# A change to a kernel

A Trainium2 kernel in raw Bass. Each change is traced through the code before it is run; then its result is given, and at the end why.

## The inputs

From the reference program:

~~~python
kernel_name = 'mk_gps_d1_gnn_r16_641b1f'
~~~

The reference program's inputs, by name, type and shape:

~~~text
x: float32 [3125, 256]
src: int32 [50000]
dst: int32 [50000]
L0_gnn_w1: float32 [256, 256]
L0_gnn_b1: float32 [256]
L0_gnn_w2: float32 [256, 256]
L0_gnn_b2: float32 [256]
L0_mix_Wqkv: float32 [768, 256]
L0_mix_bqkv: float32 [768]
L0_mix_Wproj: float32 [256, 256]
L0_mix_bproj: float32 [256]
L0_mix_temperature: float32 [1, 8, 1, 1]
L0_ffn_gate_w: float32 [256, 16]
L0_ffn_gate_b: float32 [16]
L0_ffn_w1: float32 [16, 256, 512]
L0_ffn_b1: float32 [16, 512]
L0_ffn_w2: float32 [16, 512, 256]
L0_ffn_b2: float32 [16, 256]
L0_ffn_gamma: float32 [256]
L0_ffn_beta: float32 [256]
~~~

## The kernel

This version passes the check below. Parts that the changes do not touch are left out, as marked.

~~~python
import numpy as np
import concourse.bass as bass
from concourse import mybir
from contextlib import ExitStack
F32 = mybir.dt.float32
F16 = mybir.dt.float16
BF16 = mybir.dt.bfloat16
I32 = mybir.dt.int32
I16 = mybir.dt.int16
U32 = mybir.dt.uint32
ALU = mybir.AluOpType
ACT = mybir.ActivationFunctionType
AX = mybir.AxisListType
N, D, E = 3125, 256, 50000
P, T = 125, 25
G = 5
EC = E // P
SLOT = 128
EARLY = 160
PER = 10
RING = 10
FRONT_ACT = (2, 5, 8, 11, 14)
COUNT_TILES = (2, 3, 4)
KEY_ACT = (1, 3, 5, 7, 9)
NB = T
NQ = 416
GB = 8
SETS = 3
NBATCH = NQ // GB
H, DH = 8, 32
CH = 2 * P
CHUNKS = T // 2 + 1
HALVES = 2 * CHUNKS
# ... lines 34 to 40 stand in the diff
LN_EPS = 1e-5
assert NQ * SLOT >= E + NB * (SLOT - 1) - SLOT + 1 and NT * SLOT > 2 * N + NX * (SLOT - 1) - SLOT
class Region:
    def __init__(self, tensor, start=0, end=None):
        self.tensor, self.at, self.end = tensor, start, end
    def take(self, shape, dt=F32, parts=128):
        size = int(np.prod(shape))
        words = size if dt in (F32, I32, U32) else (size + 1) // 2
        view = self.tensor[0:parts, self.at:self.at + words]
        self.at += words
        assert self.end is None or self.at <= self.end, (self.at, self.end)
        if dt is not F32:
            view = view.bitcast(dt)
        if len(shape) == 2:
            view = view.rearrange("p (a b) -> p a b", a=shape[0])
        if len(shape) == 3:
            view = view.rearrange("p (a b c) -> p a b c", a=shape[0], b=shape[1])
        return view
class Chain:
    def __init__(self, eng, sem):
        self.eng, self.sem, self.base, self.n = eng, sem, 0, 0
    def add(self, ins):
        ins.then_inc(self.sem, 1)
        self.n += 1
    def wait(self):
        self.eng.wait_ge(self.sem, self.base + self.n)
    def enter(self, i, first, per):
        self.start, self.per = self.base + self.n, per
        self.base, self.n = self.start + (i - first) * per, 0
    def leave(self, rounds):
        assert self.n == self.per, (self.n, self.per)
        self.base, self.n = self.start + rounds * self.per, 0
class Semaphores:
    def __init__(self, sem):
# ... lines 75 to 153 left out
        self.sel_mm = sem("sel_mm")
        self.q_pairs_ok = sem("q_pairs_ok")
        self.y_ld_mm = sem("y_ld_mm")
        self.y_mm = sem("y_mm")
        self.mix_ok = sem("mix_ok")
        self.proj_mm = sem("proj_mm")
        self.x_ok = sem("x_ok")
        self.nodeT_mm = sem("nodeT_mm")
        self.nodeT_ok = sem("nodeT_ok")
        self.b1_mm = sem("b1_mm")
        self.act_route_ok = sem("act_route_ok")
        self.f1_mm = sem("f1_mm")
        self.h2_ok = sem("h2_ok")
        self.f2_mm = sem("f2_mm")
        self.x2_add = sem("x2_add")
        self.ln2_stats = sem("ln2_stats")
        self.ln2_root = sem("ln2_root")
        self.xn2_ok = sem("xn2_ok")
        self.xn2T_mm = sem("xn2T_mm")
        self.xn2T_ok = sem("xn2T_ok")
        self.gate_mm = sem("gate_mm")
        self.gate_ok = sem("gate_ok")
        self.pool_route_ok = sem("pool_route_ok")
        self.route_rows_ok = sem("route_rows_ok")
        self.route_mm = sem("route_mm")
        self.tok_hot_ok = sem("tok_hot_ok")
        self.tok_ok = sem("tok_ok")
        self.tokT_mm = sem("tokT_mm")
        self.tokT_ok = sem("tokT_ok")
        self.ffn1_mm = sem("ffn1_mm")
        self.w1_ok = sem("w1_ok")
        self.relu_ok = sem("relu_ok")
# ... lines 186 to 191 stand in the diff
        self.fin_gamma = sem("fin_gamma")
        self.fin_shift = sem("fin_shift")
        self.fin_ok = sem("fin_ok")
        self.fin_ok_too = sem("fin_ok_too")
        self.stored = sem("stored")
def windows(ap, shifts, step):
    dims = list(ap.ap)
    return bass.AP(ap.tensor, ap.offset, [dims[0], [step, shifts], *dims[1:]])
def program(nc, x, src, dst, gnn_w1, gnn_b1, gnn_w2, gnn_b2, Wqkv, bqkv, Wproj, bproj, temperature,
            gate_w, gate_b, ffn_w1, ffn_b1, ffn_w2, ffn_b2, gamma, beta, out):
    ctx = ExitStack()
    with ctx:
        def sb(name, words):
            return ctx.enter_context(nc.sbuf_tensor(name, [128, words], F32))
        def sem(name):
            return ctx.enter_context(nc.semaphore(name))
        x_buf = sb("x_buf", T * D)
        node_buf = sb("node_buf", T * D)
        big = sb("big", NX * 2048)
        mid = sb("mid", 4352)
        const = Region(sb("const", 3288), 0, 3288)
        x_sb = x_buf[0:P, :].rearrange("p (t c) -> p t c", t=T)
        node = node_buf[0:P, :].rearrange("p (t c) -> p t c", t=T)
        ident = const.take([128])
        ident_h = const.take([128], BF16)
        iota_q = const.take([NQ], F16)
        iota_r = const.take([128], F16)
        iota_x = const.take([NX])
        tri = const.take([P], parts=P)
        tri_in = const.take([NB], parts=NB)
        ones = const.take([P])
        head_mask = const.take([4])
# ... lines 224 to 230 left out
        stats = const.take([T, 6], parts=P)
        mv = const.take([T, 2], parts=P)
        rstd = const.take([T], parts=P)
# ... lines 234 to 246 left out
        weight = const.take([T, 2], parts=P)
        nodeT = Region(const.tensor, edges_at, edges_at + 3 * NQ).take([2, 2, P])
        c = Region(const.tensor, edges_at, edges_at + 3 * NQ)
        tok_gather = c.take([NT], I32)
        tok_scatter = c.take([NT], I32)
        tok_expert = c.take([NT], I32, parts=1)
# ... lines 253 to 259 left out
        past_x = c.take([NT], parts=NX)
# ... lines 261 to 265 left out
        unused = c.take([NT])
        out_row = c.take([NT])
        trash = c.take([NT // 2, 2])
# ... lines 269 to 273 left out
        wqkvT = m.take([2, 3 * D])
        wprojT = m.take([2, D])
        bias_bc = m.take([4 * D], parts=P)
        bqkv_bc, b2_bc = bias_bc[:, 0:3 * D], bias_bc[:, 3 * D:4 * D]
        bsum_bc = m.take([D], parts=P)
        m = Region(mid, 4 * D, 10 * D)
        sel_f = m.take([4, 128])
        selT = m.take([4, 128])
        a_neg = m.take([2, 128])
        m = Region(mid, 4 * D, 4352)
        xn2 = m.take([2, G, D], parts=P)
        xn2T = m.take([2, 2, P])
        b1_rows = m.take([128], parts=NX * 4)
        m = Region(mid, 0, 4352)
        hot_x = m.take([NX, 2 * T], parts=P)
        run_x = m.take([NX, 2 * T], parts=P)
        hot_qx = m.take([2 * T, NT], F16, parts=P)
        m = Region(node_buf, 0, T * D)
        hot_rx = m.take([2 * T, 128], F16, parts=P)
        val_qx = m.take([2 * T, 2, NT], F16, parts=P)
        m = Region(mid, 0, 4352)
        tok_rows = m.take([4, D])
        tokT = m.take([2, 2, 128])
        w1_turn = [m.take([2 * FF])]
        hidT = m.take([2, 4, 128])
        y_rows = m.take([2, D])
        m = Region(node_buf, 0, T * D)
        b2_x = m.take([NX, D])
        gamma_bc = m.take([D], parts=P)
        beta_bc = m.take([D], parts=P)
        w1_turn.append(m.take([2 * FF]))
        experts = big[:, :].rearrange("p (e n) -> p e n", e=NX)
        m = Region(big, 0, NX * 2048)
# ... lines 307 to 312 stand in the diff
        src_i = b.take([EC], I32, parts=P)
        dst_i = b.take([EC], I32, parts=P)
        loc_f = b.take([EC], parts=P)
        bkt_h = b.take([EC], F16, parts=P)
        pos = b.take([EC], parts=P)
        slot_q = b.take([EC], parts=P)
        slot_r = b.take([EC], parts=P)
        val_dst = b.take([EC], parts=P)
        pow_loc = b.take([EC], parts=P)
        cnt = b.take([NB], parts=P)
        n_tiles = b.take([NB], parts=P)
        incl = b.take([NB], parts=P)
        off = b.take([NB], parts=P)
        n_col = b.take([1], parts=NB)
        ends = b.take([1], parts=NB)
        shift = b.take([T], parts=P)
        late_qkv = Region(big, (T - 7) * 3 * D, T * 3 * D)
        bucket_hot = late_qkv.take([NB, EC], F16, parts=P)
        sorting = b.at
        count_out = b.take([G, EC], F16, parts=P)
        selw_at = b.at
        selw = b.take([512])
        after = b.at
        b.at = sorting
        col_hot = [(b.take([NQ], BF16, parts=P), b.take([128], F16, parts=P)) for _ in range(RING)]
        col_gap = [b.take([128], F16, parts=P) for _ in range(2)]
        past_end = b.take([NQ], parts=NB)
        neg_slot_r = src_i.bitcast(F32)
        neg_val = dst_i.bitcast(F32)
        slot_bits, slot_low, slot_exp, slot_odd, slot_high = [big[:, sorting + NQ * k:sorting + NQ * (k + 1)].bitcast(I32)
                                                              for k in range(5)]
        slot_pair = big[:, sorting + NQ * 5:sorting + NQ * 6]
        b.at = sort_end = max(after, b.at)
# ... lines 346 to 358 left out
        hot_src = big[:, 0:SETS * GB * 3 * D].rearrange("p (a k c) -> p a k c", a=SETS, k=GB)[:, :, :, 2 * D:2 * D + 128]
        kv = b.take([2, 4, 128])
        kv_lin = b.take([2, 128])
        kv_diag = b.take([2, 128])
        gram = b.take([2, 128])
        k_total = b.take([2])
        v_total = b.take([2])
        head_block = b.take([128])
        den_const = b.take([128], BF16, parts=1)
        den_ones = b.take([CH], BF16, parts=1)
        bucket_pack = b.take([NQ // 4], parts=1)
        bucket_words = b.take([NQ // 4], I32, parts=1)
        q_lin = b.take([2, CH])
        q_sq = b.take([2, CH])
        den_terms = b.take([2, CH])
        den_rcp = b.take([2, CH])
        assert b.at <= sort_end
        b = Region(big, features, NX * 2048)
        pairs = b.take([H, 512], parts=P)
        kd = b.take([2, H, 48], parts=P)
        k_v_rows = b.take([2, 2, 257], parts=P)
        k_sq = b.take([2, 128], parts=P)
        b.at = features
        q_pairs = b.take([2, 4, CH])
        q_row = b.take([2, D], parts=P)
        q_rest = b.take([2, D], parts=P)
        q_parts = b.take([2, H, 3 * DH], BF16, parts=P)
        qT = b.take([2, 4 * CH], BF16, parts=96)
        mixT = b.take([2, CH])
        kvT = big[:, features:features + 1024].rearrange("p (a n) -> p a n", a=2)
        bank = [ctx.enter_context(nc.psum_tensor(f"bank{i}", [128, 512], F32)) for i in range(8)]
        def bview(i, a, c, parts=128, at=0):
            return bank[i][0:parts, at:at + a * c].rearrange("p (a c) -> p a c", a=a)
# ... lines 392 to 397 stand in the diff
        v_sum_ps = [bank[2][:, 385:386], bank[3][:, 385:386]]
        agg_ps = [bank[4 + k // 2][:, 256 * (k % 2):256 * (k % 2) + 256] for k in range(4)]
        q_partsT_ps = bank[7][0:96, :].bitcast(BF16).rearrange("p (h j n) -> p h j n", h=4, j=2)
        iota_ps = bank[7][:, 0:NQ // 2].bitcast(F16)
        msg_rows = nc.dram_tensor("msg_rows", (N, D), F32).ap()
        xn2_rows = nc.dram_tensor("xn2_rows", (N, D), F32).ap()
        moe_rows = nc.dram_tensor("moe_rows", (2 * N + 2 * SLOT, D), F32).ap()
        tiled = lambda rows: rows.rearrange("(p t) c -> p t c", t=T)
        s = Semaphores(sem)
        m_out = [sem(f"m_out{j}") for j in range(G)]
        msgs_in = [sem(f"msgs_in{k}") for k in range(SETS * GB // 2)]
        tok_in = [sem(f"tok_in{k}") for k in range(4)]
        xn2_out = [sem(f"xn2_out{k}") for k in range(2)]
        y_out = [sem(f"y_out{k}") for k in range(2)]
        fin_in = [sem(f"fin_in{g}") for g in range(T // G)]
        block = ctx.enter_context(nc.Block())
        def key_tiles(eng, tile):
            tile(0, 0)
            with eng.Fori(0, (T - 3) // 2) as i:
                tile(i * 2 + 1, 1)
                tile(i * 2 + 2, 0)
            tile(T - 2, 1)
            tile(T - 1, 0)
        def group_turns(eng, group):
            group(0, 0)
            with eng.Fori(0, (T // G - 1) // 2) as i:
                group(i * 2 + 1, 1)
                group(i * 2 + 2, 0)
        def at(t, tiles):
            return isinstance(t, int) and t in tiles
        def batch_set(n, trips=None):
            if trips is None:
                return n, n % SETS, n // SETS + 1
# ... lines 431 to 444 left out
        def _(sp):
# ... lines 446 to 491 left out
            for k in range(2):
                sp.wait_ge(y_out[k], 16 * (NT // 2))
            for g in range(T // G):
                rows = slice(G * g, G * g + G)
                for view, dram in ((pick0, moe_rows[0:N]), (pick1, moe_rows[N:2 * N]), (own, xn2_rows)):
                    for lo, hi in ((0, 112), (112, P)):
                        sp.dma_start(view[lo:hi, rows, :], tiled(dram)[lo:hi, rows, :]).then_inc(fin_in[g], 16)
            for g in range(T // G):
                rows = slice(G * g, G * g + G)
                sp.wait_ge(s.fin_ok, (G - len(VECTOR_ADDS)) * (g + 1))
                sp.wait_ge(s.fin_ok_too, len(VECTOR_ADDS) * (g + 1))
                for lo, hi in ((0, 112), (112, P)):
                    sp.dma_start(tiled(out)[lo:hi, rows, :], pick0[lo:hi, rows, :]).then_inc(s.stored, 16)
            sp.wait_ge(s.stored, 32 * (T // G))
        @block.gpsimd
        def _(pool):
# ... lines 508 to 510 left out
            zero(ident)
# ... lines 512 to 523 left out
            pool.affine_select(out=ident, in_=ident, compare_op=ALU.not_equal, fill=1.0, base=0,
# ... lines 525 to 536 left out
            pool.tensor_copy(ident_h, ident).then_inc(s.consts, 1)
# ... lines 538 to 611 left out
            pool.iota(trash, [[0, NT // 2], [SLOT, 2]], base=3 * N - MID, channel_multiplier=1,
# ... lines 613 to 618 left out
            pool.tensor_tensor(val_qx[:, :, 1, :], hot_qx, tok_pick.rearrange("p t k -> p (t k)").unsqueeze(2).broadcast_to([P, 2 * T, NT]),
# ... lines 620 to 631 left out
            for n in range(NT):
                if n + 4 < NT:
                    gather_tokens(n + 4)
                pool.wait_ge(s.y_ok, n + 1)
# ... lines 636 to 642 left out
            for t in range(T):
                pool.wait_ge(s.fin_norm, t + 1)
                pool.tensor_tensor(pick0[:, t, :], pick0[:, t, :], gamma_bc, ALU.mult).then_inc(s.fin_gamma, 1)
                if t % G not in VECTOR_ADDS:
                    pool.wait_ge(s.fin_gamma, t + 1)
                    pool.tensor_tensor(pick0[:, t, :], pick0[:, t, :], x_sb[:, t, :], ALU.add).then_inc(s.fin_ok, 1)
        @block.scalar
        def _(act):
            act.wait_ge(s.consts, 1)
            def root(lo, hi, n):
                act.wait_ge(s.ln_stats, n)
                act.activation(rstd[:, lo:hi], mv[:, lo:hi, 1], ACT.Sqrt, bias=eps_t).then_inc(s.rstd_sd, 1)
            root(0, G, 1)
            def evac_xnT(g, j):
                t = g * G + j
                act.wait_ge(s.xnT_mm, t + 1)
                act.activation(xnT[:, j, :, :], bview(0, 2, P), ACT.Copy).then_inc(s.xnT_ready, 1)
# ... lines 660 to 665 left out
            def norm_roots(lo, hi):
                act.wait_ge(s.norm_part, hi)
                act.activation(norm[:, lo:hi, 0:H], norm[:, lo:hi, 0:H], ACT.Sqrt, scale=SCALE2)
# ... lines 669 to 676 left out
            def column_value(n, buffer, i, slot):
                act.wait_ge(s.col_gap_ok, n + 1)
                act.activation(col_hot[slot][1], col_gap[buffer], ACT.Relu, scale=neg_val[:, bass.ds(i, 1)],
                               bias=val_dst[:, bass.ds(i, 1)]).then_inc(s.col_val_ok, 1)
            def counts(k):
                for n in range(G):
                    act.wait_ge(s.bucket_hot_ok, k * G + n + 1)
                    last = act.activation(count_out[:, n, :], bucket_hot[:, k * G + n, :], ACT.Copy,
# ... lines 685 to 696 left out
            def front(g, rows_follow):
                for j in range(G):
# ... lines 699 to 704 left out
                    if rows_follow:
                        act.activation(node[:, bass.ds(t + G, 1), :].rearrange("p a c -> p (a c)"),
                                       x_sb[:, bass.ds(t + G, 1), :].rearrange("p a c -> p (a c)"), ACT.Identity,
                                       scale=rstd[:, bass.ds(t + G, 1)], bias=shift[:, bass.ds(t + G, 1)]).then_inc(s.xn_row_ok, 1)
# ... lines 709 to 714 left out
                    for half in range(2):
                        last = act.activation(qkv[:, bass.ds(t, 1), 384 * half:384 * half + 384].rearrange("p a c -> p (a c)"),
                                              bank[5 + half][0:P, 0:384], ACT.Copy)
# ... lines 718 to 722 left out
                    act.activation(m_rows[:, j, :], bank[4][0:P, 0:D], ACT.Copy).then_inc(s.m_evac, 1)
# ... lines 724 to 733 left out
            for k in range(4):
                act.wait_ge(s.wT_mm, k + 1)
                got = bview(4 + k, 4, 128)
                if k < 3:
                    for i in range(2):
                        last = act.activation(wqkvT[:, :, (2 * k + i) * 128:(2 * k + i + 1) * 128],
                                              got[:, 2 * i:2 * i + 2, :], ACT.Copy)
                else:
                    for i in range(2):
                        last = act.activation(wprojT[:, :, i * 128:(i + 1) * 128], got[:, 2 * i:2 * i + 2, :], ACT.Copy)
# ... lines 744 to 753 left out
            def k_rows(t, turn):
# ... lines 755 to 757 left out
                act.activation(kd_ps[turn], kd[:, turn, 5:8, :], ACT.Copy).then_inc(s.kd_ps_ok, 1)
                if not at(t, (0, 1)):
                    act.wait_ge(s.diag_mm, t - 1)
                act.activation(k_v_rows[:, turn, :, 0:128].rearrange("p g (h d) -> p g h d", h=4),
                               kd[:, turn, :, 0:DH].rearrange("p (g h) d -> p g h d", g=2), ACT.Copy).then_inc(s.k_row_ok, 1)
                if not at(t, (0, 1)):
                    act.wait_ge(s.head_mm, t * 2 - 2)
                act.activation(k_v_rows[:, turn, :, 128:256],
                               qkv[:, bass.ds(t, 1), 2 * D:3 * D].rearrange("p a (g c) -> p (a g) c", g=2),
                               ACT.Copy).then_inc(s.v_row_ok, 1)
# ... lines 768 to 787 left out
            act.activation(selT, bview(7, 4, 128), ACT.Copy).then_inc(s.selT_ok, 1)
            def q_high(u, j):
# ... lines 790 to 793 left out
                act.activation(q_parts[:, j, :, 0:DH], q_row[:, j, :].rearrange("p (h d) -> p h d", h=H),
                               ACT.Copy).then_inc(s.q_high_ok, 1)
            def q_mid(u, j):
                act.wait_ge(s.q_rest_ok, u * 2 + j + 1)
                act.activation(q_parts[:, j, :, DH:2 * DH], q_rest[:, j, :].rearrange("p (h d) -> p h d", h=H),
                               ACT.Copy).then_inc(s.q_mid_ok, 1)
            def q_columns(u, g, tiles):
# ... lines 801 to 804 left out
                act.activation(qT[:, g, 0:4 * P * tiles].rearrange("p (h j n) -> p h j n", h=4, j=tiles),
                               q_partsT_ps[:, :, 0:tiles, 0:P], ACT.Copy).then_inc(s.qT_ok, 1)
            def q_terms(u, g, tiles):
# ... lines 808 to 812 left out
                act.activation(q_lin[:, g, 0:P * tiles], bank[6][:, 0:P * tiles], ACT.Copy)
# ... lines 814 to 855 left out
            def xn2T_of(g, turn, j):
# ... lines 857 to 860 left out
                act.activation(xn2T[:, (turn + j) % 2, :, :], bview(3 + (turn + j) % 2, 2, P), ACT.Copy).then_inc(s.xn2T_ok, 1)
            def node_columns(t):
# ... lines 863 to 865 left out
                act.activation(nodeT[:, t % 2, :, :], bview(7, 2, P), ACT.Copy).then_inc(s.nodeT_ok, 1)
            def second_pass(g, turn):
# ... lines 868 to 878 left out
                    if not at(g, (0,)):
                        for i in BEHIND[j]:
                            xn2T_of(g - 1, 1 - turn, i)
                act.wait_ge(s.ln2_stats, g + 1)
                act.activation(rstd[:, 0:G], mv[:, 0:G, 1], ACT.Sqrt, bias=eps_t).then_inc(s.ln2_root, 1)
            node_columns(0)
            node_columns(1)
            for g in range(T // G):
                second_pass(g, g % 2)
            act.wait_ge(s.b1_mm, 1)
            act.activation(b1T, bank[7][:, 0:NX * 4], ACT.Copy).then_inc(s.act_route_ok, 1)
            for i in range(G):
                xn2T_of(T // G - 1, 0, i)
            act.wait_ge(s.route_rows_ok, 1)
            act.activation(weight[:, :, 1:2], weight[:, :, 0:1], ACT.Exp).then_inc(s.act_route_ok, 1)
            act.wait_ge(s.tok_ok, 1)
            act.wait_ge(s.act_route_ok, 1)
            def relu_tile(i, j, expert):
                n = i * 4 + j
                act.wait_ge(s.ffn1_mm, n + 1)
                if not at(n, (0, 1)):
                    act.wait_ge(s.ffn2_mm, n - 1)
                apart(act)
                for c in range(4):
                    last = act.activation(hidT[:, j % 2, c, :], bview(2 + j % 2, 4, 128)[:, c, :], ACT.Relu,
                                          bias=b1T[:, bass.ds(expert * 4 + c, 1)])
                last.then_inc(s.relu_ok, 1)
            def relu_four(i):
                e = nc.values_load_multi_w_load_instructions(
                    tok_expert[:, bass.ds(i * 4, 4)], engines=[mybir.EngineType.Activation], min_val=0, max_val=NX - 1,
                    skip_runtime_bounds_check_because="clamped to the last expert when written")[1]
                for j in range(4):
                    relu_tile(i, j, e[j])
# ... lines 912 to 923 stand in the diff
            chain = Chain(dve, s.dve_chain)
            def step(ins):
                chain.add(ins)
                chain.wait()
            def moments(lo, hi):
                for t in range(lo, hi):
                    if t % G == 0:
                        dve.wait_ge(s.x_in, 32 * (t // G + 1))
                    last = dve.bn_stats(stats[:, t, :], x_sb[:, t, :])
                step(last)
                for t in range(lo, hi):
                    last = dve.bn_aggr(mv[:, t, :], stats[:, t, :])
                last.then_inc(s.ln_stats, 1)
            def inverse(lo, hi, n):
                dve.wait_ge(s.rstd_sd, n)
                step(dve.reciprocal(rstd[:, lo:hi], rstd[:, lo:hi]))
            def normalise(lo, hi):
                for t in range(lo, hi):
                    dve.tensor_scalar(node[:, t, :], x_sb[:, t, :], mv[:, t, 0:1], rstd[:, t:t + 1],
                                      ALU.subtract, ALU.mult).then_inc(s.xn_ready, 1)
            def split_bias():
                dve.wait_ge(s.bias_in, 16 * len(SMALL))
                rows = bias_bc[0:96, :]
                step(dve.tensor_copy(bias_parts, rows))
                step(dve.tensor_tensor(rows, rows, bias_parts, ALU.subtract))
                dve.tensor_copy(bias_parts[32:64, :], rows[32:64, :])
                step(dve.tensor_copy(bias_parts[64:96, :], rows[64:96, :]))
                step(dve.tensor_tensor(rows[64:96, :], rows[64:96, :], bias_parts[64:96, :], ALU.subtract))
                dve.tensor_copy(bias_parts[64:96, :], rows[64:96, :]).then_inc(s.bias_split, 1)
            def encode():
                high, rest, even, frac = slot_q, slot_r, pos, val_dst
                dve.tensor_scalar(pow_loc.bitcast(I32), loc_f, 2.0 ** 24, 2.0 ** 23, ALU.mult, ALU.add)
                step(dve.tensor_scalar(high, dst_i, 2048.0, 2048.0, ALU.is_ge, ALU.mult))
# ... lines 957 to 985 left out
            dve.scalar_tensor_tensor(shift[:, G:T], mv[:, G:T, 0], -1.0, rstd[:, G:T], ALU.mult,
# ... lines 987 to 1256 left out
            def second_pass(g, turn):
                for j in range(G + 1):
# ... lines 1259 to 1263 left out
                    if j:
# ... lines 1265 to 1267 left out
                        last = dve.bn_stats(stats[:, j - 1, :], rows)
# ... lines 1269 to 1271 left out
                for j in range(G):
                    last = dve.bn_aggr(mv[:, j, :], stats[:, j, :])
# ... lines 1274 to 1277 left out
                chain.add(dve.reciprocal(rstd[:, 0:G], rstd[:, 0:G]))
# ... lines 1279 to 1282 left out
                for j in range(G):
                    t = g * G + j
                    rows = x_sb[:, bass.ds(t, 1), :].rearrange("p a c -> p (a c)")
                    dve.tensor_scalar(xn2[:, turn, j, :], rows, mv[:, j, 0:1], rstd[:, j:j + 1], ALU.subtract,
# ... lines 1287 to 1300 left out
            dve.tensor_tensor(weight[:, :, 0:1], score[:, :, 1:2], score[:, :, 0:1], ALU.subtract).then_inc(s.route_rows_ok, 1)
# ... lines 1302 to 1335 left out
            dve.tensor_tensor(hot_qx, iota_q[0:P, 0:NT].unsqueeze(1).broadcast_to([P, 2 * T, NT]), wide(slot_qh, NT),
                              ALU.is_equal).then_inc(s.route_rows_ok, 1)
            dve.wait_ge(s.route_rows_ok, 4)
            dve.tensor_tensor(val_qx[:, :, 0, :], hot_qx, wide(tok_val.rearrange("p t k -> p (t k)"), NT), ALU.mult)
# ... lines 1340 to 1344 left out
            step(dve.tensor_scalar(weight[:, :, 0:1], weight[:, :, 1:2], 1.0, None, ALU.add))
            step(dve.reciprocal(weight[:, :, 0:1], weight[:, :, 0:1]))
            chain.add(dve.tensor_tensor(weight[:, :, 1:2], weight[:, :, 1:2], weight[:, :, 0:1], ALU.mult))
            dve.wait_ge(s.route_mm, 2)
            step(dve.tensor_copy(ends_x, bank[6][0:NX, 0:1]))
            dve.tensor_scalar(past_x, iota_q[0:NX, 0:NT], ends_x, None, ALU.is_ge).then_inc(s.route_rows_ok, 1)
            dve.wait_ge(s.route_mm, 4)
            chain.add(dve.tensor_scalar(tok_expert, bank[6][0:1, 64:64 + NT], float(NX - 1), None, ALU.min))
            dve.wait_ge(s.route_mm, 3)
            ids, picks = bank[5][:, 0:NT], bank[5][:, NT:2 * NT]
# ... lines 1355 to 1366 left out
            def y_tile(i, j, expert):
                n = i * 4 + j
                dve.wait_ge(s.ffn2_mm, n + 1)
                if not at(n, (0, 1)):
                    dve.wait_ge(y_out[j % 2], (i * 2 + j // 2) * 16)
                dve.tensor_tensor(y_rows[:, j % 2, :], bank[6 + j % 2][:, 0:D],
                                  b2_x[:, bass.ds(expert, 1), :].rearrange("p a c -> p (a c)"), ALU.add).then_inc(s.y_ok, 1)
            def chosen(at_, count):
                return nc.values_load_multi_w_load_instructions(
                    tok_expert[:, bass.ds(at_, count)], engines=[mybir.EngineType.DVE], min_val=0, max_val=NX - 1,
                    skip_runtime_bounds_check_because="clamped to the last expert when written")[1]
            def four_tiles(i):
                e = chosen(i * 4, 6)
                for j in range(4):
                    take_in(i, j + 2, e[j + 2])
                    y_tile(i, j, e[j])
            dve.wait_ge(s.tok_ok, 1)
            dve.wait_ge(s.w_in, 32 * NX)
            e = chosen(0, 2)
            take_in(0, 0, e[0])
            take_in(0, 1, e[1])
            dve.wait_ge(s.late_in, 48)
            four_tiles(0)
            with dve.Fori(1, NT // 4 - 1) as i:
                four_tiles(i)
            i = NT // 4 - 1
            e = chosen(NT - 4, 4)
            for j in range(4):
                if j < 2:
                    take_in(i, j + 2, e[j + 2])
                y_tile(i, j, e[j])
            def shift_of(g):
                dve.wait_ge(s.fin_root, g + 1)
                tiles = slice(G * g, G * g + G)
                step(dve.reciprocal(rstd[:, tiles], rstd[:, tiles]))
                dve.scalar_tensor_tensor(fin_shift[:, tiles], mv[:, tiles, 0], -1.0, rstd[:, tiles], ALU.mult,
                                         ALU.mult).then_inc(s.fin_shift, 1)
            def residual(g):
                for t in [G * g + j for j in VECTOR_ADDS]:
                    dve.wait_ge(s.fin_gamma, t + 1)
                    dve.tensor_tensor(pick0[:, t, :], pick0[:, t, :], x_sb[:, t, :], ALU.add).then_inc(s.fin_ok_too, 1)
# ... lines 1408 to 1432 stand in the diff
            mm = pe.matmul
            pe.wait_ge(s.consts, 1)
            def transpose_rows(g, j):
                t = g * G + j
                if at(g, (0, 1)):
                    pe.wait_ge(s.xn_ready, t + 1)
                else:
                    pe.wait_ge(s.xn_row_ok, t + 1 - 2 * G)
                if not at(t, (0,)):
                    pe.wait_ge(s.xnT_ready, t)
                rows = node[:, bass.ds(t, 1), :].rearrange("p a c -> p (a c)")
                for k in range(2):
                    last = pe.transpose(bview(0, 2, P)[:, k, :], rows[:, 128 * k:128 * k + 128], ident[0:P, 0:P])
                last.then_inc(s.xnT_mm, 1)
            def columns(first, place, count, values):
                for c in range(count):
                    hot_q, hot_d = col_hot[(place + c) % RING]
                    pe.wait_ge(s.col_hot_ok, first + c + 1)
                    if c in values:
                        pe.wait_ge(s.col_val_ok, values[c])
                    group = dict(start=at(first, (0,)) and c == 0, stop=at(first, (EC - count,)) and c == count - 1)
                    mm(sort_ps, hot_d, hot_q, skip_group_check=True, **group).then_inc(s.col_mm, 1)
            def early(t, step):
                if t >= T - EARLY // 16:
                    first = (t - T) * 16 + EARLY + 4 * step
                    columns(first, first, 4, {c - 4 * step: first // 16 * 5 + n + 1 for n, c in enumerate(FRONT_ACT)})
            def front(g):
                for j in range(G):
                    t = g * G + j
                    pe.wait_ge(s.xnT_ready, t + 1)
                    if not (at(g, (0,)) and j < 2):
                        pe.wait_ge(s.h_ready, t - 1 if j >= 2 else g * G)
                    for f in range(2):
                        for k in range(2):
                            last = mm(bview(2 + j % 2, 2, P)[:, f, :], w1_sb[:, k, 128 * f:128 * f + 128],
# ... lines 1468 to 1480 left out
                    for half in range(2):
                        for k in range(2):
                            mm(bank[5 + half][0:P, 0:384], xnT[:, j, k, :], wqkvT[:, k, 384 * half:384 * half + 384],
                               start=k == 0, stop=False)
                        last = mm(bank[5 + half][0:P, 0:384], one_rows[:, 0:P], bias_parts[:, 384 * half:384 * half + 384],
# ... lines 1486 to 1491 left out
                    for k in range(2):
                        mm(bank[4][0:P, 0:D], hT[:, k, :], w2_sb[:, k, :], start=k == 0, stop=False)
                    mm(bank[4][0:P, 0:D], one_rows[:, 0:P], bias_parts[:, 3 * D:4 * D], start=False, stop=True).then_inc(s.m_mm, 1)
# ... lines 1495 to 1498 left out
            for k in range(4):
                for i in range(2):
                    for c in range(2):
                        last = pe.transpose(bview(4 + k, 4, 128)[:, 2 * i + c, :], raw_w[:, 2 * k + i, 128 * c:128 * c + 128], ident)
# ... lines 1503 to 1507 left out
            mm(bank[7][0:P, 0:NB], tri, cnt, start=True, stop=True)
            mm(bank[7][0:P, 64:64 + NB], ones[0:P, :], cnt, start=True, stop=True)
            mm(bank[7][0:NB, 128:129], cnt, ones[0:P, 0:1], start=True, stop=True).then_inc(s.sort_mm, 1)
# ... lines 1511 to 1516 left out
            mm(bank[5][0:NB, 0:1], tri_in, n_col, start=True, stop=True).then_inc(s.sort_mm, 1)
            def heads(t, turn, g):
# ... lines 1519 to 1521 left out
                for h in range(4):
                    last = mm(key_bank[g][32 * h:32 * h + 32, :], k_v_rows[:, turn, g, 128 + 32 * h:160 + 32 * h], pairs[:, 4 * g + h, :],
                              start=at(t, (0,)), stop=at(t, (T - 1,)), skip_group_check=True)
                last.then_inc(s.head_mm, 1)
            def k_tile(t, turn):
# ... lines 1527 to 1535 left out
                for i in range(2):
                    last = mm(lin_ps[i], rows[:, i, 0:128], rows[:, i, :], start=at(t, (0,)), **group)
                for i in range(2):
                    mm(v_sum_ps[i], rows[:, i, 128:256], rows[:, i, 256:257], start=False, **group)
                pe.wait_ge(s.k_sq_ok, t + 1)
                for i in range(2):
                    last = mm(diag_ps[i], k_sq[:, i, :], rows[:, i, 128:256], start=False, **group)
# ... lines 1543 to 1550 left out
            mm(bank[5][0:1, 0:NQ], ones[0:NB, 0:1], past_end, start=True, stop=True).then_inc(s.sort_mm, 1)
# ... lines 1552 to 1554 left out
            for c in range(4):
                last = pe.transpose(bview(7, 4, 128)[:, c, :], sel_f[:, c, :], ident)
            last.then_inc(s.selT_mm, 1)
            for g in range(2):
                pe.wait_ge(s.kvT_ok, g + 1)
                for c in range(4):
                    last = pe.transpose(bview(4 * g, 4, 128)[:, c, :], kvT[:, g, 128 * c:128 * c + 128], ident)
                last.then_inc(s.kvT_mm, 1)
            def agg_pair(first, q, trips=None):
# ... lines 1564 to 1569 left out
                for k in (2 * q, 2 * q + 1):
                    slot = turn * GB + k
                    mm(agg_ps[k % 4], hot_src[:, turn, k, :], msgs[slot], start=True, stop=True,
                       skip_group_check=True).then_inc(s.agg_mm, 1)
            def q_rows_T(u, g, tiles):
# ... lines 1575 to 1580 left out
                for j in range(tiles):
                    last = pe.transpose(bank[6][:, P * j:P * j + P], q_row[:, j, 128 * g:128 * g + 128], ident[0:P, 0:P])
# ... lines 1583 to 1592 left out
            def gram_of(u, g, tiles):
# ... lines 1594 to 1597 left out
                mm(bank[g][:, CH:CH + P * tiles], gram[:, g, :], q_lin[:, g, 0:P * tiles], start=True, stop=True).then_inc(s.gram_mm, 1)
            def den_of(u, g, tiles):
                out_ = bank[g][:, CH:CH + P * tiles]
                pe.wait_ge(s.den_terms_ok, u * 2 + g + 1)
                mm(out_, head_block, den_terms[:, g, 0:P * tiles], start=True, stop=False)
                mm(out_, den_const, den_ones[:, 0:P * tiles], start=False, stop=True).then_inc(s.den_mm, 1)
            def y_terms(u, g, tiles):
                y = bank[g][:, 0:P * tiles]
                pe.wait_ge(s.den_rcp_ok, u * 2 + g + 1)
                mm(y, kv_lin[:, g, :], q_lin[:, g, 0:P * tiles], start=True, stop=False, skip_group_check=True)
                mm(y, kv_diag[:, g, :], q_sq[:, g, 0:P * tiles], start=False, stop=False, skip_group_check=True).then_inc(s.y_ld_mm, 1)
            def sel_of(u, g, c, tiles):
# ... lines 1610 to 1615 left out
                for b in range(2):
                    for h in (2 * b, 2 * b + 1):
                        last = mm(bview(2 + b, 2, w)[:, h % 2, :], sel[0:96, c, :], qT[:, g, w * h:w * h + w], start=True, stop=True,
                                  skip_group_check=True)
                    last.then_inc(s.sel_mm, 1)
            def y_pairs(u, g, c, tiles):
                n = u * 8 + g * 4 + c
                pe.wait_ge(s.q_pairs_ok, n * 2 + 2)
                for h in range(4):
                    last = mm(bank[g][32 * h:32 * h + 32, 0:P * tiles], kv[:, g, c, 32 * h:32 * h + 32], q_pairs[:, c % 2, h, 0:P * tiles],
                              start=False, stop=c == 3, skip_group_check=True)
                last.then_inc(s.y_mm, 1)
            def project(u, tiles):
# ... lines 1629 to 1633 left out
                for j in range(tiles):
                    for g in range(2):
                        last = mm(bview(6, 2, D, P)[:, j, :], mixT[:, g, P * j:P * j + P], wprojT[:, g, :], start=g == 0, stop=g == 1)
# ... lines 1637 to 1670 left out
            for g in range(2):
                for c in range(4):
                    last = mm(bank[1][:, 128 * g:128 * g + 128], selT[:, c, :], kv[:, g, c, :], start=c == 0, stop=c == 3,
# ... lines 1674 to 1694 left out
            def node_columns(t):
                if t:
                    pe.wait_ge(s.nodeT_ok, t)
                for k in range(2):
                    last = pe.transpose(bview(7, 2, P)[:, k, :], node[:, t, 128 * k:128 * k + 128], ident[0:P, 0:P])
                last.then_inc(s.nodeT_mm, 1)
            def up(g, turn, j):
# ... lines 1702 to 1705 left out
                for f in range(2):
                    for k in range(2):
                        last = mm(bview((turn + j) % 2, 2, P)[:, f, :], w1_sb[:, k, 128 * f:128 * f + 128],
                                  nodeT[:, t % 2, k, :], start=k == 0, stop=k == 1)
                last.then_inc(s.f1_mm, 1)
            def down(g, turn, j):
# ... lines 1712 to 1716 left out
                for k in range(2):
                    last = mm(bank[2 + 4 * slot][0:P, 0:D], hT2[:, slot, k, :], w2_sb[:, k, :], start=k == 0, stop=k == 1)
                last.then_inc(s.f2_mm, 1)
            def rows_of(g, turn, j):
# ... lines 1721 to 1724 left out
                for k in range(2):
                    last = pe.transpose(bview(3 + (turn + j) % 2, 2, P)[:, k, :], xn2[:, turn, j, 128 * k:128 * k + 128],
                                        ident[0:P, 0:P])
                last.then_inc(s.xn2T_mm, 1)
            def gate(g, turn, j):
# ... lines 1730 to 1733 left out
                for k in range(2):
                    last = mm(bank[5][0:P, NX * j:NX * j + NX], xn2T[:, (turn + j) % 2, k, :], gate_w_sb[:, k, :],
# ... lines 1736 to 1756 left out
            pe.transpose(bank[7][:, 0:NX * 4], b1_rows, ident[0:NX * 4, 0:NX * 4]).then_inc(s.b1_mm, 1)
# ... lines 1758 to 1765 left out
            mm(bank[7][0:P, 64:64 + NX], tri, count_x, start=True, stop=True)
            mm(bank[7][0:P, 128:128 + NX], ones[0:P, :], count_x, start=True, stop=True)
            mm(bank[7][0:NX, 192:193], count_x, ones[0:P, 0:1], start=True, stop=True).then_inc(s.route_mm, 1)
            pe.wait_ge(s.route_rows_ok, 3)
            mm(bank[6][0:NX, 0:1], tri_in[0:NX, 0:NX], col_x, start=True, stop=True).then_inc(s.route_mm, 1)
            pe.wait_ge(s.pool_route_ok, 2)
            for c in range(2 * T):
                if c % (2 * G) == 0:
                    pe.wait_ge(s.tok_hot_ok, c // (2 * G) + 1)
                last = mm(bank[5][:, 0:2 * NT], hot_rx[:, c, :], val_qx[:, c, :, :].rearrange("p a b -> p (a b)"),
# ... lines 1776 to 1778 left out
            mm(bank[6][0:1, 64:64 + NT], ones[0:NX, 0:1], past_x, start=True, stop=True).then_inc(s.route_mm, 1)
            def tokT_of(i, j):
# ... lines 1781 to 1784 left out
                for k in range(2):
                    last = pe.transpose(bview(j % 2, 2, 128)[:, k, :], tok_rows[:, j % 4, 128 * k:128 * k + 128], ident)
                last.then_inc(s.tokT_mm, 1)
            def up_of(i, j):
                n = i * 4 + j
                pe.wait_ge(s.tokT_ok, n + 1)
                pe.wait_ge(s.w1_ok, n + 1)
                if not at(n, (0, 1)):
                    pe.wait_ge(s.relu_ok, n - 1)
                for f in range(4):
                    for k in range(2):
                        last = mm(bview(2 + j % 2, 4, 128)[:, f, :], w1_turn[j % 2][:, FF * k + 128 * f:FF * k + 128 * f + 128],
                                  tokT[:, j % 2, k, :], start=k == 0, stop=k == 1, skip_group_check=True)
                last.then_inc(s.ffn1_mm, 1)
            def down_of(i, j, expert):
                n = i * 4 + j
                pe.wait_ge(s.relu_ok, n + 1)
                if not at(n, (0, 1)):
                    pe.wait_ge(s.y_ok, n - 1)
                w = experts[:, bass.ds(expert, 1), 1024:2048].rearrange("p a n -> p (a n)")
                for c in range(4):
                    last = mm(bank[6 + j % 2][:, 0:D], hidT[:, j % 2, c, :], w[:, D * c:D * c + D], start=c == 0, stop=c == 3)
                last.then_inc(s.ffn2_mm, 1)
            def four_tiles(i, last_one=False):
                e = nc.values_load_multi_w_load_instructions(
                    tok_expert[:, bass.ds(i * 4, 4)], engines=[mybir.EngineType.PE], min_val=0, max_val=NX - 1,
                    skip_runtime_bounds_check_because="clamped to the last expert when written")[1]
                for j in range(4):
                    if not (last_one and j == 3):
                        up_of(i, j + 1)
                    if not (last_one and j >= 2):
                        tokT_of(i, j + 2)
                    down_of(i, j, e[j])
            pe.wait_ge(s.tok_ok, 1)
            pe.wait_ge(s.w_in, 32 * NX)
            tokT_of(0, 0)
            tokT_of(0, 1)
            up_of(0, 0)
            four_tiles(0)
# ... lines 1824 to 1829 stand in the diff
def kernel(**inputs):
    import concourse.bacc as _bacc
    from concourse.bass_utils import run_bass_kernel_spmd as _run
    nc = _bacc.Bacc("TRN2", target_bir_lowering=False, num_devices=1)
    arrays, args = {}, []
    for name in INPUTS:
        a = np.ascontiguousarray(inputs[name])
        arrays[name] = a
        args.append(nc.dram_tensor(name, a.shape, mybir.dt.from_np(a.dtype), kind="ExternalInput").ap())
    args.append(nc.dram_tensor("out", (N, D), F32, kind="ExternalOutput").ap())
    program(nc, *args)
    return _run(nc, [arrays], core_ids=[0]).results[0]["out"]
~~~

## The check

Each version is built for the chip and then run in the instruction-level simulator with its race detector on. The run must end, and the outputs must be finite and agree with the reference within bounds. A version can fail by a data race, a semaphore race, a deadlock, NaN or inf, wrong values, a read of memory that it has not written, or a refusal by the build. The simulator fills memory that was never written with NaN and refuses most reads of bytes that still belong to an earlier tile. The race detector takes semaphore waits and drains, with what follows from them, as order. Queue order serves between TensorE's matmuls and transposes, except in the row-tile case below; on another engine it does not order a compute instruction's write after an earlier compute instruction's read, whatever the distance. It also counts as data races, when nothing orders them, two engines on one PSUM bank and 32-partition quadrant, reads included; two matmuls from different row tiles of one tiling mode into one bank and quadrant; and two Pool instructions in which different Q7 cores both read or both write the same 16 partitions, the cores being counted from each operand's start partition. A wait on an engine's compute instruction covers its earlier compute instructions. Most reads of SBUF or PSUM bytes last written under another tensor's name are refused, padding included.

## Change 1, to the kernel above

~~~diff
--- before.py
+++ after.py
@@ -34,7 +34,7 @@
 NX, FF = 16, 512
 NT = 64
 BEHIND = [[], [], [0, 1], [2, 3], [4]]
-VECTOR_ADDS = (3, 4)
+VECTOR_ADDS = (1, 3, 4)
 MAGIC = 12582912.0
 MID = 1562
 SCALE2 = float(DH) ** 0.5
@@ -186,6 +186,8 @@
         self.ffn2_mm = sem("ffn2_mm")
         self.y_ok = sem("y_ok")
         self.beta_ok = sem("beta_ok")
+        self.fin_diag = sem("fin_diag")
+        self.fin_sum = sem("fin_sum")
         self.fin_stats = sem("fin_stats")
         self.fin_root = sem("fin_root")
         self.fin_norm = sem("fin_norm")
@@ -307,6 +309,7 @@
         pick0 = m.take([T, D], parts=P)
         pick1 = m.take([T, D], parts=P)
         own = m.take([T, D], parts=P)
+        diag = m.take([2 * T, P], parts=P)
         b = Region(big, 0, NX * 2048)
         qkv = b.take([T, 3 * D], parts=P)
         phase = b.at
@@ -392,6 +395,7 @@
         lin_ps = [bank[2][:, 0:257], bank[3][:, 0:257]]
         diag_ps = [bank[2][:, 257:385], bank[3][:, 257:385]]
         sort_ps = bank[1][:, 0:NQ]
+        fin_ps = [bank[k][0:P, 0:D] for k in range(8)]
         ranks = bank[1][0:P, 0:EC]
         key_bank = [bank[0], bank[4]]
         kd_ps = [bank[5 + i][0:P, 0:144].rearrange("p (h d) -> p h d", h=3) for i in range(2)]
@@ -912,12 +916,16 @@
             relu_four(0)
             with act.Fori(1, NT // 4) as i:
                 relu_four(i)
+            act.wait_ge(s.ffn2_mm, NT)
+            for t in range(T):
+                for k in range(2):
+                    act.activation(diag[:, 2 * t + k, :], ident[0:P, 0:P], ACT.Copy, scale=weight[:, t, k:k + 1]).then_inc(s.fin_diag, 1)
             for g in range(T // G):
                 act.wait_ge(s.fin_stats, g + 1)
                 act.activation(rstd[:, g * G:g * G + G], mv[:, g * G:g * G + G, 1], ACT.Sqrt, bias=eps_t).then_inc(s.fin_root, 1)
                 act.wait_ge(s.fin_shift, g + 1)
                 for t in range(G * g, G * g + G):
-                    act.activation(pick0[:, t, :], pick1[:, t, :], ACT.Identity, scale=rstd[:, t:t + 1],
+                    act.activation(pick0[:, t, :], fin_ps[t % 8], ACT.Identity, scale=rstd[:, t:t + 1],
                                    bias=fin_shift[:, t:t + 1]).then_inc(s.fin_norm, 1)
         @block.vector
         def _(dve):
@@ -1408,25 +1416,16 @@
             dve.wait_ge(s.beta_ok, T)
             for g in range(T // G):
                 tiles = range(G * g, G * g + G)
-                dve.wait_ge(fin_in[g], 6 * 16)
                 for t in tiles:
-                    last = dve.scalar_tensor_tensor(pick0[:, t, :], pick0[:, t, :], weight[:, t, 0:1], own[:, t, :], ALU.mult, ALU.add)
-                step(last)
-                for t in tiles:
-                    last = dve.scalar_tensor_tensor(pick1[:, t, :], pick1[:, t, :], weight[:, t, 1:2], pick0[:, t, :], ALU.mult, ALU.add)
-                step(last)
-                for t in tiles:
-                    last = dve.bn_stats(stats[:, t, :], pick1[:, t, :])
+                    dve.wait_ge(s.fin_sum, t + 1)
+                    last = dve.bn_stats(stats[:, t, :], fin_ps[t % 8])
                 step(last)
                 for t in tiles:
                     last = dve.bn_aggr(mv[:, t, :], stats[:, t, :])
                 last.then_inc(s.fin_stats, 1)
+                shift_of(g)
                 if g:
-                    shift_of(g - 1)
-                if g > 1:
-                    residual(g - 2)
-            shift_of(T // G - 1)
-            residual(T // G - 2)
+                    residual(g - 1)
             residual(T // G - 1)
         @block.tensor
         def _(pe):
@@ -1824,6 +1823,16 @@
             with pe.Fori(1, NT // 4 - 1) as i:
                 four_tiles(i)
             four_tiles(NT // 4 - 1, last_one=True)
+            pe.wait_ge(s.y_ok, NT)
+            for t in range(T):
+                if t % G == 0:
+                    pe.wait_ge(fin_in[t // G], 6 * 16)
+                pe.wait_ge(s.fin_diag, 2 * t + 2)
+                if t >= 8:
+                    pe.wait_ge(s.fin_norm, t - 7)
+                mm(fin_ps[t % 8], diag[:, 2 * t, :], pick0[:, t, :], start=True, stop=False)
+                mm(fin_ps[t % 8], diag[:, 2 * t + 1, :], pick1[:, t, :], start=False, stop=False)
+                mm(fin_ps[t % 8], ident[0:P, 0:P], own[:, t, :], start=False, stop=True).then_inc(s.fin_sum, 1)
 INPUTS = ("x src dst L0_gnn_w1 L0_gnn_b1 L0_gnn_w2 L0_gnn_b2 L0_mix_Wqkv L0_mix_bqkv L0_mix_Wproj L0_mix_bproj "
           "L0_mix_temperature L0_ffn_gate_w L0_ffn_gate_b L0_ffn_w1 L0_ffn_b1 L0_ffn_w2 L0_ffn_b2 L0_ffn_gamma "
           "L0_ffn_beta").split()
~~~

### Trace

1. The diff, hunk by hunk.
 - `VECTOR_ADDS` goes from (3, 4) to (1, 3, 4). It is used by Pool's last loop, `residual` and SP's two waits.
 - Two semaphores are added, `fin_diag` and `fin_sum`.
 - `diag = m.take([2 * T, P])` is placed in `big` after `own`.
 - `fin_ps` names columns 0:256 of partitions 0:125 in all eight PSUM banks.
 - ScalarE waits for `ffn2_mm` at NT, writes 50 diagonals, and its normalising activation now reads `fin_ps[t % 8]` in place of `pick1`.
 - VectorE loses the `fin_in` wait and both `scalar_tensor_tensor` loops. `bn_stats` reads PSUM, `shift_of(g)` moves into trip g, and `residual` runs one group behind.
 - TensorE gains three matmuls per tile, with waits on `y_ok`, `fin_in`, `fin_diag` and `fin_norm`.

2. `diag` space. `pick0`, `pick1` and `own` take 3·25·256 = 19200 words, and `diag` takes 50·125 = 6250, ending at 25450. `big` has 16·2048 = 32768 words, so no SBUF is added. The bytes belonged to experts 9 to 12. Could ScalarE overwrite weights still being read? It waits for `ffn2_mm` at 64. `down_of` increments once per tile, so 64 is the last. Tile 63 waited on `relu_ok` 64, which needed `ffn1_mm` 64, which needed `w1_ok` 64. The W1 takes (`take_in` on VectorE, body left out) and the W2 reads have therefore ended. The weight loads are behind `pe.wait_ge(s.w_in, 32 * NX)`. Closed by `act.wait_ge(s.ffn2_mm, NT)`.

3. Is the diagonal right? `diag[:, 2t+k, :]` is `ident[0:P, 0:P]` scaled per partition by `weight[:, t, k:k+1]`, so entry (p, m) is w[p] at p = m. The Trainium skill ("TensorE: Matmul & The Clock Gate") gives lhsT.T @ rhs, so row m of the sum is w0[m]·pick0[m] + w1[m]·pick1[m] + own[m], as the removed lines had it. Off-diagonal zeros multiply other rows, which must be finite: all 125 partitions are loaded by the (0, 112) and (112, P) DMAs from real token rows, and the old code used every one of them.

4. Who orders `weight` and `ident` for ScalarE? `weight` was last written by VectorE before its `y_tile` calls. TensorE's tile n waits `y_ok` n − 1, and ScalarE waits for `ffn2_mm` 64, so VectorE's earlier work is covered. `ident` precedes Pool's `consts` increment, and ScalarE opens with `act.wait_ge(s.consts, 1)`. Copy with a [P, 1] scale fits the engine's scale operand, which may be a per-partition pointer. Both operands are SBUF fp32 starting at partition 0.

5. PSUM banks on first use, t = 0..7. Could a prior reader remain? `pe.wait_ge(s.y_ok, NT)` covers all `y_tile` reads of banks 6 and 7. Those follow `ffn2_mm` 64, which follows `relu_ok` 64 (banks 2 and 3) and `tokT_ok` 64 (banks 0 and 1). Routing reads of banks 5 and 6 on VectorE are before its `y_ok` increments. ScalarE's reads of banks 3, 4 and 7 in the second pass and `b1T` precede its `relu_ok` increments. All are covered.

6. Bank reuse. At t = 8, TensorE writes bank 0 after `fin_norm` ≥ 1, the activation of tile 0. That activation followed `fin_shift` 1, which VectorE issues after its waited `bn_stats` of tile 0. Both readers are done. At t = 16, the wait is 9, tile 8, in bank 0. At t = 24, it is 17, tile 16. Each matches t − 8.

7. Can VectorE and ScalarE read one bank together? ScalarE normalises tiles 0..4 in banks 0..4 while VectorE takes stats of 5..9 in banks 5, 6, 7, 0, 1. VectorE's read of tile 8 needs `fin_sum` 9, hence TensorE's tile 8, hence ScalarE finished with tile 0. Tile 9 likewise needs `fin_norm` 2. Within a group ScalarE reads only after `fin_shift` g + 1, which follows that group's `step(last)`. No pair shares a bank unordered.

8. Deadlock? Group g ends at t = 5g + 4, whose matmul needs `fin_norm` 5g − 3. Activations up to 5g need only `fin_shift` g, given by `shift_of(g-1)` in the preceding trip. For g = 1 the need is 2 of 5 available; for g = 2 it is 7 of 10; for g = 4 it is 17 of 20. Keeping the old deferral would have left `fin_shift` 1 behind `fin_sum` 10, but the diff moved it. `shift_of(g)` waits `fin_root` g + 1, which ScalarE gives straight after `fin_stats` g + 1. `residual(g-1)` waits `fin_gamma` up to 5g; Pool needs only `fin_norm` 5g. ScalarE's 50 diagonals need nothing from the tail. No cycle.

9. `pick0` is written by ScalarE where TensorE reads it. The `fin_sum` increment sits on tile t's third matmul, and matmuls complete in order, so the first two have ended. VectorE waits `fin_sum`, then `fin_stats`, `fin_root` and `fin_shift` lead to ScalarE's write. The loads are ordered too: TensorE waits `fin_in[t // G]` at 96, which is six DMAs of 16, at t = 0, 5, 10, 15 and 20. The removed VectorE wait guarded direct accesses that are now gone; its later `pick0` accesses go through `fin_gamma`.

10. Writes after reads on VectorE. `bn_stats` writes `stats[:, t]` that `bn_aggr` read in the second pass. Does the removed `step` matter? `fin_sum` 1 comes from TensorE after `y_ok` 64, which covers VectorE's second pass. `bn_aggr` follows `step(last)`. `rstd` groups are disjoint, and ScalarE's root is behind `fin_stats`.

11. `VECTOR_ADDS` counts. Pool adds residues 0 and 2, so `fin_ok` reaches 2 per group. VectorE adds 1, 3 and 4, so `fin_ok_too` reaches 3 per group. SP waits (5 − 3)(g + 1) and 3(g + 1); the final values are 10 and 15, all supplied. Every add waits its own `fin_gamma` t + 1.

12. Operand legality. Each output is 256 fp32, 1 KiB inside one bank. K = M = 125, all fp32, one row tile. `start=True` on the first matmul clears the bank's bits, and the next two accumulate. VectorE reads one PSUM tensor input in `bn_stats`, 256 long; ScalarE reads PSUM, which is allowed. Pool touches only SBUF. Two semaphores on top of those shown stay below the 256 on the core, of which some are reserved.

13. Weighing. No fault was found. The riskiest access is TensorE's overwrite of bank t % 8 from t = 8 against VectorE's and ScalarE's reads, closed by `pe.wait_ge(s.fin_norm, t - 7)` with `shift_of(g)` inside trip g. What remains is doubt about left-out lines and the builder's view of Copy with a pointer scale. The forecast is a pass.

Verdict before the run: it passes the check (chance of passing: 90 in 100).

### Result

The version passed the check.

## Why change 1 passed

A near version failed with a data race:

~~~text
PsumBankConflict: PSUM bank conflict (core 0): DVE READ(bank0) and the earlier PE WRITE(bank0) both use PSUM bank 0, partitions 0-31, and nothing orders them: the earlier instruction is PE instruction #4102 and engine DVE is only synchronized with PE instructions through #4099.
Prior Instruction I-15036 :  PE Matmult out=[dt.float32@bank0_set+256:[[512, 125], [1, 256]]] in=[dt.float32@big_set+13056:[[32768, 125], [1, 256]], dt.float32@const_set:[[3288, 125], [1, 125]]] start_tensor_calc=False stop_tensor_calc=True tile_size=(128, 128) tile_position=(0, 0)  update:S[fin_sum]++1
[cut]
~~~

From that version to this one:

~~~diff
--- before.py
+++ after.py
@@ -396,5 +396,5 @@
         diag_ps = [bank[2][:, 257:385], bank[3][:, 257:385]]
         sort_ps = bank[1][:, 0:NQ]
-        fin_ps = [bank[k // 2][0:P, D * (k % 2):D * (k % 2) + D] for k in range(16)]
+        fin_ps = [bank[k][0:P, 0:D] for k in range(8)]
         ranks = bank[1][0:P, 0:EC]
         key_bank = [bank[0], bank[4]]
@@ -926,5 +926,5 @@
                 act.wait_ge(s.fin_shift, g + 1)
                 for t in range(G * g, G * g + G):
-                    act.activation(pick0[:, t, :], fin_ps[t % 16], ACT.Identity, scale=rstd[:, t:t + 1],
+                    act.activation(pick0[:, t, :], fin_ps[t % 8], ACT.Identity, scale=rstd[:, t:t + 1],
                                    bias=fin_shift[:, t:t + 1]).then_inc(s.fin_norm, 1)
         @block.vector
@@ -1419,15 +1419,12 @@
                 for t in tiles:
                     dve.wait_ge(s.fin_sum, t + 1)
-                    last = dve.bn_stats(stats[:, t, :], fin_ps[t % 16])
+                    last = dve.bn_stats(stats[:, t, :], fin_ps[t % 8])
                 step(last)
                 for t in tiles:
                     last = dve.bn_aggr(mv[:, t, :], stats[:, t, :])
                 last.then_inc(s.fin_stats, 1)
+                shift_of(g)
                 if g:
-                    shift_of(g - 1)
-                if g > 1:
-                    residual(g - 2)
-            shift_of(T // G - 1)
-            residual(T // G - 2)
+                    residual(g - 1)
             residual(T // G - 1)
         @block.tensor
@@ -1832,9 +1829,9 @@
                     pe.wait_ge(fin_in[t // G], 6 * 16)
                 pe.wait_ge(s.fin_diag, 2 * t + 2)
-                if t >= 16:
-                    pe.wait_ge(s.fin_norm, t - 15)
-                mm(fin_ps[t % 16], diag[:, 2 * t, :], pick0[:, t, :], start=True, stop=False)
-                mm(fin_ps[t % 16], diag[:, 2 * t + 1, :], pick1[:, t, :], start=False, stop=False)
-                mm(fin_ps[t % 16], ident[0:P, 0:P], own[:, t, :], start=False, stop=True).then_inc(s.fin_sum, 1)
+                if t >= 8:
+                    pe.wait_ge(s.fin_norm, t - 7)
+                mm(fin_ps[t % 8], diag[:, 2 * t, :], pick0[:, t, :], start=True, stop=False)
+                mm(fin_ps[t % 8], diag[:, 2 * t + 1, :], pick1[:, t, :], start=False, stop=False)
+                mm(fin_ps[t % 8], ident[0:P, 0:P], own[:, t, :], start=False, stop=True).then_inc(s.fin_sum, 1)
 INPUTS = ("x src dst L0_gnn_w1 L0_gnn_b1 L0_gnn_w2 L0_gnn_b2 L0_mix_Wqkv L0_mix_bqkv L0_mix_Wproj L0_mix_bproj "
           "L0_mix_temperature L0_ffn_gate_w L0_ffn_gate_b L0_ffn_w1 L0_ffn_b1 L0_ffn_w2 L0_ffn_b2 L0_ffn_gamma "
~~~

The riskiest place is the PSUM banks that TensorE now fills while VectorE and ScalarE read. `fin_ps = [bank[k][0:P, 0:D] for k in range(8)]` gives each tile in flight a whole bank. TensorE refills a bank only after `pe.wait_ge(s.fin_norm, t - 7)`: tile 8 into bank 0 needs `fin_norm` 1. That activation came after `fin_shift` 1, which VectorE issued after `step(last)` on its `bn_stats`. Both readers are finished. `shift_of(g)` inside trip g supplies those increments in time, since tile 9 needs `fin_norm` 2 while group 1 is still being summed.

The near version put two tiles in one bank, `bank[k // 2][0:P, D * (k % 2):...]`. Tile 1 then wrote bank 0 from column 256 while `dve.wait_ge(s.fin_sum, t + 1)` covered tile 0 only. The message shows that pair: a Matmult with `out` at `bank0_set+256` updating `fin_sum`, and a DVE read of bank 0 synchronised only through #4099, three PE instructions before #4102, one tile. The columns are disjoint, but the PSUM page states the rule by bank and 32-partition quadrant.

On a chip. No chip run of this version is shown, and a pass in the simulator leaves that open.

The trace in hindsight. The forecast was right. Steps 5 to 8 decided it: first use, reuse after `fin_norm`, the two readers kept apart, and no cycle.

Step 2 holds in its words "The bytes belonged to experts 9 to 12". `diag` covers words 19200 to 25450 of `big`; at 2048 words per expert that is experts 9 to 12 (18432 to 26624), so the recount upholds it. 

Step 2 rested on the left-out body of `take_in`, and step 5 on left-out waits of the second pass; the pass settles both for the simulator. It also settles the doubt over Copy with a pointer scale.

To carry over. When a TensorE result is read straight from PSUM by two engines, check each write against every reader per bank and quadrant, not per column range, and check that the wait guarding bank reuse can be met in the order the other engines issue their work.
